# A change to a kernel

A Trainium2 kernel in raw Bass. Each change is traced through the code before it is run; then its result is given, and at the end why.

## The inputs

The reference program's inputs, by name, type and shape:

~~~text
L0_attn_x: float32 [8, 512, 128]
L0_attn_ln0_g: float32 [128]
L0_attn_ln0_b: float32 [128]
L0_attn_ln1_g: float32 [128]
L0_attn_ln1_b: float32 [128]
L0_attn_time_decay: float32 [128]
L0_attn_time_first: float32 [128]
L0_attn_tm_k: float32 [128]
L0_attn_tm_v: float32 [128]
L0_attn_tm_r: float32 [128]
L0_attn_Wk: float32 [128, 128]
L0_attn_Wv: float32 [128, 128]
L0_attn_Wr: float32 [128, 128]
L0_attn_Wo: float32 [128, 128]
L0_attn_cm_k: float32 [128]
L0_attn_cm_r: float32 [128]
L0_attn_Wck: float32 [128, 512]
L0_attn_Wcv: float32 [512, 128]
L0_attn_Wcr: float32 [128, 128]
L0_ffn_ln1_g: float32 [128]
L0_ffn_ln1_b: float32 [128]
L0_ffn_ln2_g: float32 [128]
L0_ffn_ln2_b: float32 [128]
L0_ffn_Wq: float32 [128, 128]
L0_ffn_Wk: float32 [128, 128]
L0_ffn_Wv: float32 [128, 128]
L0_ffn_Wo: float32 [128, 128]
L0_ffn_Wg: float32 [128, 8]
L0_ffn_W1: float32 [8, 128, 512]
L0_ffn_b1: float32 [8, 512]
L0_ffn_W2: float32 [8, 512, 128]
L0_ffn_b2: float32 [8, 128]
~~~

## The kernel

This version passes the check below. Parts that the changes do not touch are left out, as marked.

~~~python
from contextlib import ExitStack
import concourse.bass as bass
from concourse import mybir
F32 = mybir.dt.float32
F32R = mybir.dt.float32r
U32 = mybir.dt.uint32
ALU = mybir.AluOpType
ACT = mybir.ActivationFunctionType
AX_X = mybir.AxisListType.X
P = 128
EPS = 1e-5
VEC = ["L0_attn_ln0_g", "L0_attn_ln0_b", "L0_attn_ln1_g", "L0_attn_ln1_b", "L0_attn_time_decay",
       "L0_attn_time_first", "L0_attn_tm_k", "L0_attn_tm_v", "L0_attn_tm_r", "L0_attn_cm_k",
       "L0_attn_cm_r", "L0_ffn_ln1_g", "L0_ffn_ln1_b", "L0_ffn_ln2_g", "L0_ffn_ln2_b"]
SQUARE = ["L0_attn_Wk", "L0_attn_Wv", "L0_attn_Wr", "L0_attn_Wo", "L0_attn_Wcr",
# ... lines 16 to 18 left out
        self.sem, self.per, self.start = handle, per, start
    def at(self, b, k):
        return b * self.per + (k + self.start)
    def due(self, b, k):
        return not isinstance(b, int) or self.at(b, k) > self.start
class Chain:
    def __init__(self, engine, handle, per):
        self.engine, self.sem, self.per = engine, handle, per
# ... lines 27 to 38 left out
def build(nc, t, out):
    x = t["L0_attn_x"]
    B, T, C = x.shape
    NT = T // P
    F = t["L0_attn_Wck"].shape[1]
    NF = F // P
    E = t["L0_ffn_Wg"].shape[1]
    H, DH = 16, C // 16
    G = 4
    NG = H // G
    HW = P // G
    RS = 3 * DH
    RM = RS + 2
    SCALE = float(DH) ** -0.5
    NEG = -1e38
    assert C == P and T == 512 and E == 8 and NF == 4
    with ExitStack() as ctx:
        def sb(name, shape, dt=F32):
            return ctx.enter_context(nc.sbuf_tensor(name, shape, dt))
        def bank(name, shape):
            return ctx.enter_context(nc.psum_tensor(name, shape, F32))
        def sig(name, per=1, start=0):
            return Signal(ctx.enter_context(nc.semaphore(name)), per, start)
        def sem(name):
            return ctx.enter_context(nc.semaphore(name))
        sq = {n: sb(n, [P, C]) for n in SQUARE}
        wck = sb("wck", [P, F])
        wcv = sb("wcv", [P, NF, C])
        wg = sb("wg", [P, E])
        b2 = sb("b2", [E, C])
        w1h = sb("w1h", [P, E, F], F32R)
        w1l = sb("w1l", [P, E, F], F32R)
        w2 = sb("w2", [P, E, NF, C])
        NV = len(VEC)
        rows = sb("rows", [NV + E * NF, P])
        cols = sb("cols", [P, NV + E * NF])
        ident = sb("ident", [P, P])
        half = sb("half", [P, NT])
# ... lines 77 to 82 stand in the diff
        col = {n: cols[:, i:i + 1] for i, n in enumerate(VEC)}
        X = sb("X", [P, NT, C])
        Z0 = sb("Z0", [P, NT, C])
        ZA = sb("ZA", [P, NT, C])
        XA = sb("XA", [P, T + 1])
        D = sb("D", [P, T])
        MK = sb("MK", [P, T])
        MV = sb("MV", [P, T])
        MR = sb("MR", [P, T])
        K = sb("K", [P, T])
        V = sb("V", [P, T])
        R = sb("R", [P, T])
# ... lines 95 to 105 left out
        KK = EE
# ... lines 107 to 110 left out
        QA = sb("QA", [P, NT, H, HW])
        KA = sb("KA", [P, NT, H, HW])
        VA = sb("VA", [P, NT, H, HW])
# ... lines 114 to 122 left out
        Q2 = sb("Q2", [P, 2, T], F32R)
        PT = sb("PT", [P, 2 * G, T])
        CT = sb("CT", [P, T])
        RD = sb("RD", [P, NT, G])
        CX = sb("CX", [P, NT, H, DH])
        Z1b = sb("Z1b", [P, NT, C])
        CXT = sb("CXT", [P, T])
        Y3 = sb("Y3", [P, NT, C])
        XZ = sb("XZ", [P, NT, C])
        RES = sb("RES", [P, NT, C])
        ZM = sb("ZM", [P, NT, C])
        MT = sb("MT", [P, T])
        MH = sb("MH", [P, T], F32R)
        ML = sb("ML", [P, T], F32R)
        H1 = sb("H1", [P, 2, NF, T])
# ... lines 138 to 141 left out
        EX = sb("EX", [P, NT, E])
        PR = sb("PR", [P, NT, E])
# ... lines 144 to 146 left out
        K0 = sb("K0", [P, NT, E])
        K1 = sb("K1", [P, NT, E])
        g1 = sb("g1", [P, NT])
        g2 = sb("g2", [P, NT])
        WT = sb("WT", [P, NT, E])
        WTT = CXT[0:E, :]
        psA = bank("psA", [P, T])
# ... lines 154 to 160 stand in the diff
        s_w1 = sem("s_w1")
        s_w2 = sem("s_w2")
        s_ident = sem("s_ident")
        s_const = sem("s_const")
        s_colT = sem("s_colT")
        s_cols = sem("s_cols")
# ... lines 167 to 184 stand in the diff
        x_used = sig("x_used")
        h_stats = sig("h_stats")
        h_rstd = sig("h_rstd")
        zh_ready = sig("zh_ready")
        hd_ready = sig("hd_ready")
        hmix_ready = sig("hmix_ready", 3)
# ... lines 191 to 198 left out
        n2_ready = sig("n2_ready")
        g_ready = sig("g_ready")
        kk_ready = sig("kk_ready", NF)
# ... lines 202 to 226 stand in the diff
        def expert_chunks(s):
            if s < 6:
                return []
# ... lines 230 to 242 left out
        def chunk(ap, c):
            return ap[:, c * P:(c + 1) * P]
        def heads(ap):
            return ap.rearrange("p (c h d) -> p c h d", h=H, d=DH)
        def tokens(ap):
            return ap.rearrange("p (c n) -> p c n", c=NT)
# ... lines 249 to 267 left out
        def extras(s, *parts):
            for b, table in parts:
                if b is not None:
                    for step in table.get(s, ()):
                        step(b)
# ... lines 273 to 306 left out
        def _(pool):
# ... lines 308 to 344 left out
            def head_norm(b):
# ... lines 346 to 351 left out
                shift(b, "ZA").then_inc(hd_ready.sem, 1)
# ... lines 353 to 359 left out
            def norm_1(b):
# ... lines 361 to 364 left out
            def tail_shift(b):
                shift(b, "xc").then_inc(d_ready.sem, 1)
            def square(b):
                for f in range(NF):
                    pool.wait_ge(a_taken, use(b, f"kk{f}") + 1)
                    pool.tensor_tensor(KK[:, f, :], KK[:, f, :], KK[:, f, :], ALU.mult).then_inc(kk_ready.sem, 1)
            def norm_2(b):
# ... lines 372 to 379 left out
            def copy_q(b):
                pool.wait_ge(hi_ready.sem, hi_ready.at(b, 2))
                apart(pool)
# ... lines 383 to 390 stand in the diff
                own_c.begin(b)
                pool.wait_ge(c_stats.sem, c_stats.at(b, 1))
                apart(pool)
# ... lines 394 to 400 stand in the diff
            CORE = {12: (keep,)}
            POST = {0: (c_norm,), 3: (c_split,)}
            def turn(tail, head, core, post, slots=range(SLOTS)):
                for s in slots:
                    extras(s, (post, POST), (core, CORE), (tail, TAIL), (head, HEAD))
            over(pool, turn)
        @block.scalar
        def _(act):
            act.wait_ge(s_colT, 1)
            act.activation(cols[:, :], psA[:, 0:NV + E * NF], ACT.Copy).then_inc(s_cols, 1)
# ... lines 411 to 426 stand in the diff
                act.wait_ge(args_ready.sem, args_ready.at(b, 1))
                act.activation(EE[:, :, :], EE[:, :, :], ACT.Exp).then_inc(exps_ready.sem, 1)
            def rows_1(b):
                act.wait_ge(a_full, use(b, "xc") + 1)
                affine(XA[:, 1:T + 1], psA[:, :], "L0_attn_ln1_g", "L0_attn_ln1_b").then_inc(a_taken, 1)
            def relu(f):
                def step(b):
                    act.wait_ge(a_full, use(b, f"kk{f}") + 1)
                    act.activation(KK[:, f, :], psA[:, :], ACT.Relu).then_inc(a_taken, 1)
                return step
            def receptance(b):
                act.wait_ge(a_full, use(b, "rr") + 1)
                act.activation(RT[:, :, :], tokens(psA[:, :]), ACT.Tanh, scale=0.5).then_inc(a_taken, 1)
            def rows_2(b):
                act.wait_ge(a_full, use(b, "zh") + 1)
                affine(HT[:, :], psA[:, :], "L0_ffn_ln1_g", "L0_ffn_ln1_b").then_inc(a_taken, 1)
            def take_kt(g):
                def step(b):
                    act.wait_ge(a_full, use(b, f"kt{g}") + 1)
                    act.activation(KT[:, g, :], psA[:, :], ACT.Copy).then_inc(a_taken, 1)
                return step
            def take_v(b):
                if v_full.due(b, 0):
                    act.wait_ge(v_full.sem, v_full.at(b, 0))
# ... lines 451 to 508 stand in the diff
        @block.tensor
        def _(pe):
            pe.wait_ge(s_ident, 2)
            pe.wait_ge(s_vec, N_VEC)
            pe.transpose(psA[:, 0:NV + E * NF], rows[:, :], ident[0:NV + E * NF, 0:NV + E * NF]).then_inc(s_colT, 1)
# ... lines 514 to 516 left out
            def transposes(dst, src):
                for c in range(NT):
                    last = pe.transpose(chunk(dst, c), src[:, c, :], ident[:, :])
                return last
            def to_tokens(dst, src, w):
                for c in range(NT):
                    last = pe.matmul(chunk(dst, c), chunk(src, c), w, start=True, stop=True)
                return last
            def head_rows(b):
                pe.wait_ge(zh_ready.sem, zh_ready.at(b, 1))
# ... lines 527 to 537 stand in the diff
                to_tokens(psA, GT, sq["L0_attn_Wo"][:, :]).then_inc(a_full, 1)
            def rows_1(b):
                pe.wait_ge(za_ready.sem, za_ready.at(b, 1))
                pe.wait_ge(a_taken, use(b, "xc"))
                transposes(psA, ZA).then_inc(a_full, 1)
            def channel_mix_in(f):
                def step(b):
                    if f == 0:
                        pe.wait_ge(mix_ready.sem, mix_ready.at(b, 1))
                    pe.wait_ge(a_taken, use(b, f"kk{f}"))
                    pe.matmul(psA[:, :], chunk(wck, f), MK[:, :], start=True, stop=True).then_inc(a_full, 1)
                return step
            def receptance(b):
                pe.wait_ge(mix_ready.sem, mix_ready.at(b, 2))
                pe.wait_ge(a_taken, use(b, "rr"))
                to_tokens(psA, MR, sq["L0_attn_Wcr"][:, :]).then_inc(a_full, 1)
            def channel_mix_out():
                for c in range(NT):
                    for f in range(NF):
                        last = pe.matmul(chunk(psA, c), chunk(KK[:, f, :], c), wcv[:, f, :],
                                         start=(f == 0), stop=(f == NF - 1))
                return last
            def channel_mix(b):
# ... lines 561 to 563 left out
            def rows_2(b):
# ... lines 565 to 567 left out
            def project_k(b):
# ... lines 569 to 571 left out
            def project_q(b):
                pe.wait_ge(a_taken, use(b, "q"))
                to_tokens(psA, HT, sq["L0_ffn_Wq"][:, :]).then_inc(a_full, 1)
            def project_v(b):
                pe.wait_ge(a_taken, use(b, "v"))
                to_tokens(psA, HT, sq["L0_ffn_Wv"][:, :]).then_inc(a_full, 1)
            def turn_k(g):
                def step(b):
                    pe.wait_ge(hi_copied.sem, hi_copied.at(b, 1))
                    pe.wait_ge(a_taken, use(b, f"kt{g}"))
                    transposes(psA, KA[:, :, g * G:(g + 1) * G, :].rearrange("p c h w -> p c (h w)")).then_inc(a_full, 1)
                return step
            def turn_q(g):
                def step(b):
                    pe.wait_ge(hi_copied.sem, hi_copied.at(b, 2))
                    pe.wait_ge(a_taken, use(b, f"qt{g}"))
                    transposes(psA, QA[:, :, g * G:(g + 1) * G, :].rearrange("p c h w -> p c (h w)")).then_inc(a_full, 1)
                return step
            def score(b, g, u):
                c, j = divmod(u, G)
                n = g * NT * G + u
                if u == 0:
                    pe.wait_ge(a_taken, use(b, f"qt{g}") + 1)
                if s_taken.due(b, n - 1):
                    pe.wait_ge(s_taken.sem, s_taken.at(b, n - 1))
                r = slice(j * HW, j * HW + RS)
# ... lines 598 to 620 stand in the diff
                for j in range(G):
                    r = slice(j * HW, (j + 1) * HW)
                    last = pe.matmul(psV[r, :], VA[:, c, g * G + j, :], PT[:, (c % 2) * G + j, :],
                                     start=(c == 0), stop=(c == NT - 1))
                last.then_inc(v_full.sem, 1)
            def context(b, g):
                pe.wait_ge(ct_ready.sem, ct_ready.at(b, g + 1))
                for c in range(NT):
                    last = pe.transpose(chunk(psV, c), chunk(CT, c), ident[:, :])
# ... lines 630 to 683 stand in the diff
                    g, k = divmod(s, PER)
                    nxt = core if g + 1 < NG else tail
                    tiles = score_tiles(k) if nxt is not None else ()
                    chunks = expert_chunks(s) if post is not None else ()
# ... lines 688 to 725 stand in the diff
                if core is not None:
                    c_ctx(core)
                if post is not None:
                    for c in range(NT):
                        for f in range(NF):
                            expert(post, E - 1, c, f)
            over(pe, turn)
        @block.vector
        def _(dve):
# ... lines 735 to 752 left out
            def stats(own, src, st, mv):
                for c in range(NT):
                    last = dve.bn_stats(st[:, c, :], src[:, c, :])
# ... lines 756 to 758 left out
                for c in range(NT):
                    last = dve.bn_aggr(mv[:, c, :], st[:, c, :])
                return last
            def normed(dst, src, mv, rs):
                for c in range(NT):
                    last = dve.tensor_scalar(dst[:, c, :], src[:, c, :], mv[:, c, 0:1], rs[:, c:c + 1],
# ... lines 765 to 809 left out
            def stats_1(b):
# ... lines 811 to 814 left out
            def norm_1(b):
                dve.wait_ge(a_rstd.sem, a_rstd.at(b, 1))
                normed(ZA, Y1, mvA, rsA[:, 0, :]).then_inc(za_ready.sem, 1)
            def mixes(b):
# ... lines 819 to 821 left out
            def stats_2(b):
# ... lines 823 to 827 left out
                dve.wait_ge(a_taken, use(b, "kv") + 1)
                if kept.due(b, 0):
                    dve.wait_ge(kept.sem, kept.at(b, 0))
                dve.tensor_tensor(X1[:, :, :], RT[:, :, :], Y1[:, :, :], ALU.add).then_inc(x_used.sem, 1)
# ... lines 832 to 834 left out
            def norm_2(b):
                dve.wait_ge(a_rstd.sem, a_rstd.at(b, 2))
                normed(ZA, X1, mvA, rsA[:, 3, :]).then_inc(za_ready.sem, 1)
                normed(Z1, X1, mvA, rsA[:, 0, :]).then_inc(z1_ready.sem, 1)
            def split_k(b):
                dve.wait_ge(a_full, use(b, "k") + 1)
                dve.tensor_copy(KA[:, :, :, 0:DH].bitcast(F32R), heads(psA[:, :])).then_inc(hi_ready.sem, 1)
                dve.wait_ge(hi_ready.sem, hi_ready.at(b, 1))
# ... lines 843 to 850 stand in the diff
                dve.tensor_tensor(QA[:, :, :, 2 * DH:RS], heads(psA[:, :]), QA[:, :, :, 0:DH],
                                  ALU.subtract).then_inc(a_taken, 1)
            def take_qt(g):
                def step(b):
                    dve.wait_ge(a_full, use(b, f"qt{g}") + 1)
                    dve.tensor_copy(Q1[:, g, :], psA[:, :]).then_inc(a_taken, 1)
                return step
            def maximum(b, g, u):
                c, j = divmod(u, G)
                n = g * NT * G + u
                dve.wait_ge(s_full.sem, s_full.at(b, n + 1))
                dve.tensor_reduce(NM[:, c, g * G + j:g * G + j + 1], psS[:, n % 2, :], AX_X, ALU.max,
                                  negate=True).then_inc(s_taken.sem, 1)
            def maxima_beside_q(b, g):
                own_m.begin(b, g)
                dve.wait_ge(s_taken.sem, s_taken.at(b, (g + 1) * NT * G))
                hs = slice(g * G, (g + 1) * G)
                own_m.link(dve.tensor_copy(QA[:, :, hs, RS].bitcast(F32R), NM[:, :, hs]))
                dve.tensor_tensor(QA[:, :, hs, RS + 1], NM[:, :, hs], QA[:, :, hs, RS],
                                  ALU.subtract).then_inc(m_ready.sem, 1)
            def context_t(b, g):
                dve.wait_ge(v_full.sem, v_full.at(b, (g + 1) * NT))
                dve.tensor_copy(CT[:, :], psV[:, :]).then_inc(ct_ready.sem, 1)
            def context(b, g):
# ... lines 875 to 882 stand in the diff
                                  RD[:, :, :].unsqueeze(3).to_broadcast([P, NT, G, DH]), ALU.mult).then_inc(cx_ready.sem, 1)
                if g == NG - 1:
                    own_x.end()
# ... lines 886 to 895 stand in the diff
                normed(ZM, Y3, mvC, rsC[:, 0, :]).then_inc(zm_ready.sem, 1)
# ... lines 897 to 906 stand in the diff
                own_c.link(dve.reciprocal(g2[:, :], g1[:, :]))
                own_c.step(dve.tensor_tensor(PR[:, :, :], EX[:, :, :], bc(g2[:, :]), ALU.mult))
                own_c.wait()
                apart(dve)
                for c in range(NT):
                    last = dve.max(M8[:, c, :], PR[:, c, :])
                own_c.step(last)
                own_c.wait()
                apart(dve)
                for c in range(NT):
                    last = dve.max_index(I8[:, c, :], M8[:, c, :], PR[:, c, :])
                own_c.link(last)
                own_c.link(dve.tensor_copy(IF[:, :, :], I8[:, :, 0:2]))
                experts = iota[:, :].unsqueeze(1).to_broadcast([P, NT, E])
                dve.tensor_tensor(K0[:, :, :], experts, bc(IF[:, :, 0]), ALU.is_equal)
                own_c.link(dve.tensor_tensor(K1[:, :, :], experts, bc(IF[:, :, 1]), ALU.is_equal))
                own_c.link(dve.tensor_tensor(K0[:, :, :], K0[:, :, :], K1[:, :, :], ALU.add))
                own_c.link(dve.tensor_tensor(K1[:, :, :], PR[:, :, :], K0[:, :, :], ALU.mult))
                own_c.link(dve.tensor_reduce(g1[:, :], K1[:, :, :], AX_X, ALU.add))
# ... lines 926 to 938 stand in the diff
                    last = dve.scalar_tensor_tensor(out=RES[:, c, :], in0=chunk(psY, c), scalar=WT[:, c, e:e + 1],
                                                    in1=RES[:, c, :], op0=ALU.mult, op1=ALU.add)
# ... lines 941 to 967 stand in the diff
                                add_expert(post, e)
                if post is not None:
                    add_expert(post, E - 1)
                if isinstance(tail, int) and tail == 0:
# ... lines 972 to 991 left out
~~~

## The check

Each version is built for the chip and then run in the instruction-level simulator with its race detector on. The run must end, and the outputs must be finite and agree with the reference within bounds. A version can fail by a data race, a semaphore race, a deadlock, NaN or inf, wrong values, a read of memory that it has not written, or a refusal by the build. The simulator fills memory that was never written with NaN and refuses most reads of bytes that still belong to an earlier tile. The race detector takes semaphore waits and drains, with what follows from them, as order. Queue order serves between TensorE's matmuls and transposes, except in the row-tile case below; on another engine it does not order a compute instruction's write after an earlier compute instruction's read, whatever the distance. It also counts as data races, when nothing orders them, two engines on one PSUM bank and 32-partition quadrant, reads included; two matmuls from different row tiles of one tiling mode into one bank and quadrant; and two Pool instructions in which different Q7 cores both read or both write the same 16 partitions, the cores being counted from each operand's start partition. A wait on an engine's compute instruction covers its earlier compute instructions. Most reads of SBUF or PSUM bytes last written under another tensor's name are refused, padding included.

## Change 1, to the kernel above

~~~diff
--- before.py
+++ after.py
@@ -77,6 +77,7 @@
         iota = sb("iota", [P, E])
         idle = sb("idle", [P, 2, 16])
         idle_turn = [0, 0]
+        idle_act = sb("idle_act", [P, 1])
         idle_dve = sb("idle_dve", [P, 1])
         wdec = sb("wdec", [P, 1])
         wrow = sb("wrow", [P, T])
@@ -154,7 +155,7 @@
         psS = bank("psS", [P, 2, T])
         psT = bank("psT", [P, 2, T])
         psV = bank("psV", [P, T])
-        psH = bank("psH", [P, T])
+        psX = bank("psX", [P, T])
         psY = bank("psY", [P, T])
         s_vec = sem("s_vec")
         s_sq = sem("s_sq")
@@ -167,18 +168,18 @@
         s_dec = sem("s_dec")
         s_wrow = sem("s_wrow")
         s_w1s = sem("s_w1s")
-        USES = ["wo", "xc"] + [f"kk{f}" for f in range(NF)] + ["rr", "kv", "zh", "k", "kt0", "q", "ZA", "qt0",
-                "K", "V", "R", "kt1", "qt1", "v", "kt2", "qt2", "kt3", "qt3"]
-        HEAD_USES = [u for u in USES if u.isupper()]
+        USES = ["q2_1", "wo", "xc", "kk0", "q2_2", "kk1", "kk2", "kk3", "rr", "kv", "zh", "k", "kt0", "q2_3", "q", "ZA",
+                "qt0", "K", "V", "R", "kt1", "qt1", "q2_0", "v", "kt2", "qt2", "kt3", "qt3"]
+        def turns_late(u):
+            return -1 if u.isupper() else int(u in ("q2_1", "q2_2", "q2_3"))
         def use(b, name):
-            if name in HEAD_USES:
-                if isinstance(b, int) and b == 0:
-                    return HEAD_USES.index(name)
-                return b * len(USES) + (len(HEAD_USES) - len(USES) + USES.index(name))
-            at = USES.index(name)
-            if isinstance(b, int) and b == B - 1:
-                at -= sum(u in HEAD_USES for u in USES[:at])
-            return b * len(USES) + (len(HEAD_USES) + at)
+            late, at = turns_late(name), USES.index(name)
+            if not isinstance(b, int):
+                before = use(3, name) - 3 * len(USES)
+                return b * len(USES) + before
+            own = b + late
+            return sum(0 <= n - turns_late(u) < B and (n < own or i < at)
+                       for n in range(-1, own + 1) for i, u in enumerate(USES))
         a_full = sem("a_full")
         a_taken = sem("a_taken")
         x_in = sig("x_in", 16)
@@ -202,25 +203,24 @@
         z1_ready = sig("z1_ready")
         hi_ready = sig("hi_ready", 2)
         hi_copied = sig("hi_copied", 2)
-        NS, NX = NG * NT * G, NG * (NT * G + 1)
+        NS = NG * NT * G
         s_full = sig("s_full", NS)
         s_taken = sig("s_taken", NS)
-        t_full = sig("t_full", NX)
-        t_taken = sig("t_taken", NX)
+        t_full = sig("t_full", NS)
+        t_taken = sig("t_taken", NS)
         m_ready = sig("m_ready", NG)
         v_full = sig("v_full", NG * NT)
         c_full = sig("c_full", NG)
         ct_ready = sig("ct_ready", NG)
         cx_ready = sig("cx_ready", NG)
         kept = sig("kept")
-        NH = 6 + E * NF
-        H_CTX, H_OUT, H_ROWS, H_LOGITS, H_GATE, H_BIAS = 0, 1, 2, 3, 4 + 2 * NF, 5 + 2 * NF
-        h_full = sig("h_full", NH)
-        h_taken = sig("h_taken", NH)
+        X_CTX, X_OUT, X_ROWS, X_LOGITS, X_GATE, X_BIAS = range(6)
+        x_full = sig("x_full", 6)
+        x_taken = sig("x_taken", 6)
+        h_full = sig("h_full", E * NF)
+        h_taken = sig("h_taken", E * NF, start=1)
         y_full = sig("y_full", E)
         y_taken = sig("y_taken", E, start=1)
-        def h_use(e, f):
-            return 4 + e * NF + f + 2 * (e >= 2)
         SCORES = (2, 3, 4, 4, 3, 0, 0, 0)
         def score_tiles(k):
             return range(sum(SCORES[:k]), sum(SCORES[:k + 1]))
@@ -383,8 +383,8 @@
                 pool.tensor_copy(QA[:, :, :, DH:2 * DH], QA[:, :, :, 0:DH]).then_inc(hi_copied.sem, 1)
             def keep(b):
                 pool.wait_ge(z1_ready.sem, z1_ready.at(b, 1))
-                if h_taken.due(b - 1, H_BIAS + 1):
-                    pool.wait_ge(h_taken.sem, h_taken.at(b - 1, H_BIAS + 1))
+                if x_taken.due(b - 1, X_BIAS + 1):
+                    pool.wait_ge(x_taken.sem, x_taken.at(b - 1, X_BIAS + 1))
                 pool.tensor_tensor(XZ[:, :, :], X1[:, :, :], Z1[:, :, :], ALU.add)
                 pool.tensor_scalar(Z1b[:, :, :], Z1[:, :, :], 1.0, None, ALU.mult).then_inc(kept.sem, 1)
             def c_norm(b):
@@ -394,7 +394,7 @@
                 rstd(own_c, mvC, rsC, False).then_inc(c_rstd.sem, 1)
                 own_c.end()
             def c_split(b):
-                pool.wait_ge(h_taken.sem, h_taken.at(b, H_ROWS + 1))
+                pool.wait_ge(x_taken.sem, x_taken.at(b, X_ROWS + 1))
                 pool.tensor_tensor(ML[:, :], MT[:, :], MH[:, :].bitcast(F32), ALU.subtract).then_inc(ml_ready.sem, 1)
             HEAD = {20: (head_norm,), 24: (head_shift,), 27: (head_sigmoid,)}
             TAIL = {4: (side,), 8: (norm_1,), 10: (tail_shift,), 13: (square,), 17: (norm_2,), 20: (copy_k,), 22: (copy_q,)}
@@ -411,16 +411,19 @@
             act.wait_ge(s_cols, 1)
             act.activation(wdec[:, :], col["L0_attn_time_decay"], ACT.Exp).then_inc(s_dec, 1)
             act.wait_ge(s_const, N_CONST)
+            act.activation(idle_act[:, :], half[:, 0:1], ACT.Copy).then_inc(h_taken.sem, 1)
             def affine(dst, src, g, c):
                 return act.activation(dst, src, ACT.Identity, bias=col[c], scale=col[g])
             def head_rows(b):
                 act.wait_ge(a_full, use(b, "ZA") + 1)
                 affine(XA[:, 1:T + 1], psA[:, :], "L0_attn_ln0_g", "L0_attn_ln0_b").then_inc(a_taken, 1)
-            def head_kv(b):
+            def head_k(b):
                 act.wait_ge(a_full, use(b, "K") + 1)
                 act.activation(K[:, :], psA[:, :], ACT.Copy).then_inc(a_taken, 1)
+            def head_v(b):
                 act.wait_ge(a_full, use(b, "V") + 1)
                 act.activation(V[:, :], psA[:, :], ACT.Copy).then_inc(a_taken, 1)
+            def head_r(b):
                 act.wait_ge(a_full, use(b, "R") + 1)
                 act.activation(R[:, :], psA[:, :], ACT.Tanh, scale=0.5).then_inc(a_taken, 1)
             def wkv_exps(b):
@@ -451,58 +454,52 @@
                 act.wait_ge(a_full, use(b, "v") + 1)
                 act.activation(VA[:, :, :, 0:DH], heads(psA[:, :]), ACT.Copy).then_inc(a_taken, 1)
             def q2(b, g):
-                n = g * (NT * G + 1)
+                act.wait_ge(a_full, use(b, f"q2_{g}") + 1)
+                act.activation(Q2[:, g % 2, :], psA[:, :], ACT.Copy).then_inc(a_taken, 1)
+            def exps(b, g, c, j):
+                n = g * NT * G + c * G + j
+                if j == 0 and v_full.due(b, g * NT + c - 1):
+                    act.wait_ge(v_full.sem, v_full.at(b, g * NT + c - 1))
                 act.wait_ge(t_full.sem, t_full.at(b, n + 1))
-                act.activation(Q2[:, g % 2, :], psT[:, n % 2, :], ACT.Copy).then_inc(t_taken.sem, 1)
-            def exps(b, g, c):
-                for j in range(G):
-                    n = g * (NT * G + 1) + 1 + c * G + j
-                    if j == 0:
-                        if v_full.due(b, g * NT + c - 1):
-                            act.wait_ge(v_full.sem, v_full.at(b, g * NT + c - 1))
-                    act.wait_ge(t_full.sem, t_full.at(b, n + 1))
-                    act.activation(PT[:, (c % 2) * G + j, :], psT[:, n % 2, :], ACT.Exp,
-                                   scale=SCALE).then_inc(t_taken.sem, 1)
+                act.activation(PT[:, (c % 2) * G + j, :], psT[:, n % 2, :], ACT.Exp,
+                               scale=SCALE).then_inc(t_taken.sem, 1)
             def c_ctx(b):
-                act.wait_ge(h_full.sem, h_full.at(b, H_CTX + 1))
-                act.activation(CXT[:, :], psH[:, :], ACT.Copy).then_inc(h_taken.sem, 1)
+                act.wait_ge(x_full.sem, x_full.at(b, X_CTX + 1))
+                act.activation(CXT[:, :], psX[:, :], ACT.Copy).then_inc(x_taken.sem, 1)
             def c_norm(b):
-                act.wait_ge(h_full.sem, h_full.at(b, H_ROWS + 1))
-                affine(MH[:, :], psH[:, :], "L0_ffn_ln2_g", "L0_ffn_ln2_b")
-                affine(MT[:, :], psH[:, :], "L0_ffn_ln2_g", "L0_ffn_ln2_b").then_inc(h_taken.sem, 1)
+                act.wait_ge(x_full.sem, x_full.at(b, X_ROWS + 1))
+                affine(MH[:, :], psX[:, :], "L0_ffn_ln2_g", "L0_ffn_ln2_b")
+                affine(MT[:, :], psX[:, :], "L0_ffn_ln2_g", "L0_ffn_ln2_b").then_inc(x_taken.sem, 1)
             def c_gate(b):
-                act.wait_ge(h_taken.sem, h_taken.at(b, H_LOGITS + 1))
+                act.wait_ge(x_taken.sem, x_taken.at(b, X_LOGITS + 1))
                 act.activation(EX[:, :, :], EX[:, :, :], ACT.Exp).then_inc(ex_ready.sem, 1)
             def c_gate_t(b):
-                act.wait_ge(h_full.sem, h_full.at(b, H_GATE + 1))
-                act.activation(WTT, psH[0:E, :], ACT.Copy).then_inc(h_taken.sem, 1)
+                act.wait_ge(x_full.sem, x_full.at(b, X_GATE + 1))
+                act.activation(WTT, psX[0:E, :], ACT.Copy).then_inc(x_taken.sem, 1)
             def gelu(b, e, f):
                 if e >= 2 and f == 0:
                     act.wait_ge(y_full.sem, y_full.at(b, e - 1))
-                act.wait_ge(h_full.sem, h_full.at(b, h_use(e, f) + 1))
-                act.activation(H1[:, e % 2, f, :], psH[:, :], ACT.Gelu_apprx_tanh,
+                act.wait_ge(h_full.sem, h_full.at(b, e * NF + f + 1))
+                act.activation(H1[:, e % 2, f, :], psT[:, f % 2, :], ACT.Gelu_apprx_tanh,
                                bias=cols[:, NV + e * NF + f:NV + e * NF + f + 1]).then_inc(h_taken.sem, 1)
-            HEAD = {23: (head_rows,), 26: (head_kv,)}
-            TAIL = {0: (wkv_exps,), 10: (rows_1,), 13: (relu(0), relu(1)), 14: (relu(2), relu(3)), 15: (receptance,),
-                    19: (rows_2,), 21: (take_kt(0),), 28: (take_kt(1),), 29: (take_v,), 30: (take_kt(2),), 31: (take_kt(3),)}
-            POST = {2: (c_norm,), 8: (c_gate_t,)}
+            HEAD = {23.5: (head_rows,), 26: (head_k,), 26.5: (head_v,), 27: (head_r,)}
+            TAIL = {0: (wkv_exps,), 10: (rows_1,), 12.5: (relu(0),), 13.5: (relu(1),), 14: (relu(2),), 14.5: (relu(3),), 15: (receptance,),
+                    19: (rows_2,), 20.5: (take_kt(0),), 28: (take_kt(1),), 29.5: (take_v,), 30: (take_kt(2),), 31: (take_kt(3),)}
+            POST = {2: (c_norm,), 4: (c_gate,), 8: (c_gate_t,)}
             def turn(tail, head, core, post, slots=range(SLOTS)):
                 for s in slots:
                     g, k = divmod(s, PER)
-                    chunks = (k - NT) % 2 * 2, (k - NT) % 2 * 2 + 1
-                    if post is not None and s in (4,):
-                        c_gate(post)
-                    if k >= NT and post is not None:
-                        gelu(post, 2 * g + (k - NT) // 2, chunks[0])
-                    extras(s, (post, POST), (head, HEAD), (tail, TAIL))
-                    if k < NT and core is not None:
-                        exps(core, g, k)
-                    if k == 5:
-                        nxt = core if g + 1 < NG else tail
-                        if nxt is not None:
-                            q2(nxt, (g + 1) % NG)
-                    if k >= NT and post is not None:
-                        gelu(post, 2 * g + (k - NT) // 2, chunks[1])
+                    for i in range(2):
+                        extras(s + i / 2, (post, POST), (head, HEAD), (tail, TAIL))
+                        if k < NT and core is not None:
+                            exps(core, g, k, 2 * i)
+                            exps(core, g, k, 2 * i + 1)
+                        if k >= NT and post is not None:
+                            gelu(post, 2 * g + (k - NT) // 2, (k - NT) % 2 * 2 + i)
+                        if k == 5 and i == 0:
+                            nxt = core if g + 1 < NG else tail
+                            if nxt is not None:
+                                q2(nxt, (g + 1) % NG)
                 if core is not None:
                     c_ctx(core)
             over(act, turn)
@@ -527,11 +524,18 @@
                 if not isinstance(b, int) or b > 0:
                     pe.wait_ge(a_taken, use(b, "ZA"))
                 transposes(psA, ZA).then_inc(a_full, 1)
-            def head_kv(b):
-                for i, (u, n, m) in enumerate((("K", "L0_attn_Wk", MK), ("V", "L0_attn_Wv", MV), ("R", "L0_attn_Wr", MR))):
-                    pe.wait_ge(hmix_ready.sem, hmix_ready.at(b, i + 1))
-                    pe.wait_ge(a_taken, use(b, u))
-                    pe.matmul(psA[:, :], sq[n][:, :], m[:, :], start=True, stop=True).then_inc(a_full, 1)
+            def head_k(b):
+                pe.wait_ge(hmix_ready.sem, hmix_ready.at(b, 1))
+                pe.wait_ge(a_taken, use(b, "K"))
+                pe.matmul(psA[:, :], sq["L0_attn_Wk"][:, :], MK[:, :], start=True, stop=True).then_inc(a_full, 1)
+            def head_v(b):
+                pe.wait_ge(hmix_ready.sem, hmix_ready.at(b, 2))
+                pe.wait_ge(a_taken, use(b, "V"))
+                pe.matmul(psA[:, :], sq["L0_attn_Wv"][:, :], MV[:, :], start=True, stop=True).then_inc(a_full, 1)
+            def head_r(b):
+                pe.wait_ge(hmix_ready.sem, hmix_ready.at(b, 3))
+                pe.wait_ge(a_taken, use(b, "R"))
+                pe.matmul(psA[:, :], sq["L0_attn_Wr"][:, :], MR[:, :], start=True, stop=True).then_inc(a_full, 1)
             def time_mix_out(b):
                 pe.wait_ge(g_ready.sem, g_ready.at(b, 1))
                 pe.wait_ge(a_taken, use(b, "wo"))
@@ -598,23 +602,22 @@
                 pe.matmul(psS[:, n % 2, :], chunk(Q1[r, g, :], c), KT[r, g, :],
                           start=True, stop=True).then_inc(s_full.sem, 1)
             def q2(b, g):
-                n = g * (NT * G + 1)
                 pe.wait_ge(m_ready.sem, m_ready.at(b, g + 1))
-                if t_taken.due(b, n - 1):
-                    pe.wait_ge(t_taken.sem, t_taken.at(b, n - 1))
-                transposes(psT[:, n % 2, :], QA[:, :, g * G:(g + 1) * G, :].rearrange(
-                    "p c h w -> p c (h w)")).then_inc(t_full.sem, 1)
-            def score_t(b, g, c, j):
-                n = g * (NT * G + 1) + 1 + c * G + j
+                pe.wait_ge(a_taken, use(b, f"q2_{g}"))
+                transposes(psA, QA[:, :, g * G:(g + 1) * G, :].rearrange("p c h w -> p c (h w)")).then_inc(a_full, 1)
+            def score_t(b, post, g, c, j):
+                n = g * NT * G + c * G + j
                 if c == 0 and j == 0:
-                    pe.wait_ge(t_taken.sem, t_taken.at(b, n))
+                    pe.wait_ge(a_taken, use(b, f"q2_{g}") + 1)
+                    if post is not None and h_taken.due(post, 2 * NF * g):
+                        pe.wait_ge(h_taken.sem, h_taken.at(post, 2 * NF * g))
                 if t_taken.due(b, n - 1):
                     pe.wait_ge(t_taken.sem, t_taken.at(b, n - 1))
                 r = slice(j * HW, j * HW + RM)
                 pe.matmul(psT[:, n % 2, :], chunk(KT[r, g, :], c), Q2[r, g % 2, :],
                           start=True, stop=True).then_inc(t_full.sem, 1)
             def times_v(b, g, c):
-                pe.wait_ge(t_taken.sem, t_taken.at(b, g * (NT * G + 1) + 1 + (c + 1) * G))
+                pe.wait_ge(t_taken.sem, t_taken.at(b, g * NT * G + (c + 1) * G))
                 if c == 0:
                     if cx_ready.due(b, g):
                         pe.wait_ge(cx_ready.sem, cx_ready.at(b, g))
@@ -630,54 +633,59 @@
                 last.then_inc(c_full.sem, 1)
             def c_ctx(b):
                 pe.wait_ge(cx_ready.sem, cx_ready.at(b, NG))
-                if h_taken.due(b, H_CTX):
-                    pe.wait_ge(h_taken.sem, h_taken.at(b, H_CTX))
-                transposes(psH, CX[:, :, :, :].rearrange("p c h d -> p c (h d)")).then_inc(h_full.sem, 1)
+                if x_taken.due(b, X_CTX):
+                    pe.wait_ge(x_taken.sem, x_taken.at(b, X_CTX))
+                transposes(psX, CX[:, :, :, :].rearrange("p c h d -> p c (h d)")).then_inc(x_full.sem, 1)
             def c_out(b):
-                pe.wait_ge(h_taken.sem, h_taken.at(b, H_OUT))
-                to_tokens(psH, CXT, sq["L0_ffn_Wo"][:, :]).then_inc(h_full.sem, 1)
+                pe.wait_ge(x_taken.sem, x_taken.at(b, X_OUT))
+                to_tokens(psX, CXT, sq["L0_ffn_Wo"][:, :]).then_inc(x_full.sem, 1)
             def c_norm(b):
-                pe.wait_ge(h_taken.sem, h_taken.at(b, H_ROWS))
+                pe.wait_ge(x_taken.sem, x_taken.at(b, X_ROWS))
                 pe.wait_ge(zm_ready.sem, zm_ready.at(b, 1))
-                transposes(psH, ZM).then_inc(h_full.sem, 1)
+                transposes(psX, ZM).then_inc(x_full.sem, 1)
             def c_logits(b):
-                pe.wait_ge(h_taken.sem, h_taken.at(b, H_LOGITS))
-                for c in range(NT):
-                    last = pe.matmul(psH[:, c * E:(c + 1) * E], chunk(MT, c), wg[:, :], start=True, stop=True)
-                last.then_inc(h_full.sem, 1)
+                pe.wait_ge(x_taken.sem, x_taken.at(b, X_LOGITS))
+                for c in range(NT):
+                    last = pe.matmul(psX[:, c * E:(c + 1) * E], chunk(MT, c), wg[:, :], start=True, stop=True)
+                last.then_inc(x_full.sem, 1)
             def c_gate(b):
                 pe.wait_ge(wt_ready.sem, wt_ready.at(b, 1))
-                pe.wait_ge(h_taken.sem, h_taken.at(b, H_GATE))
-                for c in range(NT):
-                    last = pe.transpose(chunk(psH[0:E, :], c), WT[:, c, :], ident[:, :])
-                last.then_inc(h_full.sem, 1)
+                pe.wait_ge(x_taken.sem, x_taken.at(b, X_GATE))
+                for c in range(NT):
+                    last = pe.transpose(chunk(psX[0:E, :], c), WT[:, c, :], ident[:, :])
+                last.then_inc(x_full.sem, 1)
             def c_bias(b):
-                pe.wait_ge(h_taken.sem, h_taken.at(b, H_BIAS))
-                to_tokens(psH, WTT, b2[:, :]).then_inc(h_full.sem, 1)
-            def hidden(b, e, f):
-                if e == 0 and f == 0:
+                pe.wait_ge(x_taken.sem, x_taken.at(b, X_BIAS))
+                to_tokens(psX, WTT, b2[:, :]).then_inc(x_full.sem, 1)
+            def hidden(b, core, e, f):
+                n = e * NF + f
+                if n == 0:
                     pe.wait_ge(s_w1s, 1)
-                pe.wait_ge(h_taken.sem, h_taken.at(b, h_use(e, f)))
+                if n % (2 * NF) == 0 and core is not None:
+                    pe.wait_ge(t_taken.sem, t_taken.at(core, (n // (2 * NF) + 1) * NT * G))
+                elif n > 1:
+                    pe.wait_ge(h_taken.sem, h_taken.at(b, n - 1))
                 w = slice(f * P, (f + 1) * P)
-                pe.matmul(psH[:, :], w1h[:, e, w], MH[:, :], start=True, stop=False)
-                pe.matmul(psH[:, :], w1l[:, e, w], MH[:, :], start=False, stop=False)
-                if e == 0 and f == 0:
+                bank = psT[:, f % 2, :]
+                pe.matmul(bank, w1h[:, e, w], MH[:, :], start=True, stop=False)
+                pe.matmul(bank, w1l[:, e, w], MH[:, :], start=False, stop=False)
+                if n == 0:
                     pe.wait_ge(ml_ready.sem, ml_ready.at(b, 1))
-                pe.matmul(psH[:, :], w1h[:, e, w], ML[:, :], start=False, stop=True).then_inc(h_full.sem, 1)
+                pe.matmul(bank, w1h[:, e, w], ML[:, :], start=False, stop=True).then_inc(h_full.sem, 1)
             def expert(b, e, c, f):
                 if c == 0 and f == 0:
                     pe.wait_ge(s_w2, 16)
-                    pe.wait_ge(h_taken.sem, h_taken.at(b, h_use(e, NF - 1) + 1))
+                    pe.wait_ge(h_taken.sem, h_taken.at(b, (e + 1) * NF))
                     pe.wait_ge(y_taken.sem, y_taken.at(b, e))
                 last = pe.matmul(chunk(psY, c), chunk(H1[:, e % 2, f, :], c), w2[:, e, f, :],
                                  start=(f == 0), stop=(f == NF - 1))
                 if c == NT - 1 and f == NF - 1:
                     last.then_inc(y_full.sem, 1)
-            HEAD = {23: (head_rows,), 26: (head_kv,)}
-            TAIL = {7: (time_mix_out,), 10: (rows_1,), 13: (channel_mix_in(0), channel_mix_in(1)),
-                    14: (channel_mix_in(2), channel_mix_in(3)), 15: (receptance,), 16: (channel_mix,), 19: (rows_2,),
-                    20: (project_k,), 21: (turn_k(0),), 22: (project_q,), 24: (turn_q(0),), 28: (turn_k(1), turn_q(1)),
-                    29: (project_v,), 30: (turn_k(2), turn_q(2)), 31: (turn_k(3), turn_q(3))}
+            HEAD = {23.5: (head_rows,), 26: (head_k,), 26.5: (head_v,), 27: (head_r,)}
+            TAIL = {7: (time_mix_out,), 10: (rows_1,), 12.5: (channel_mix_in(0),), 13.5: (channel_mix_in(1),),
+                    14: (channel_mix_in(2),), 14.5: (channel_mix_in(3),), 15: (receptance,), 16: (channel_mix,), 19: (rows_2,),
+                    20: (project_k,), 20.5: (turn_k(0),), 22: (project_q,), 24: (turn_q(0),), 28: (turn_k(1),), 29: (turn_q(1),),
+                    29.5: (project_v,), 30: (turn_k(2),), 30.5: (turn_q(2),), 31: (turn_k(3),), 31.5: (turn_q(3),)}
             POST = {0: (c_out,), 2: (c_norm,), 3: (c_logits,), 8: (c_gate,), 9: (c_bias,)}
             def turn(tail, head, core, post, slots=range(SLOTS)):
                 for s in slots:
@@ -688,38 +696,39 @@
                     early = [(e, c) for e, c in chunks if c == NT - 1 or s == SLOTS - 1]
                     late = [(e, c) for e, c in chunks if c == 0 or s == SLOTS - 2]
                     mid = [(e, c) for e, c in chunks if (e, c) not in early + late]
-                    if k < NT or post is None:
-                        extras(s, (post, POST), (head, HEAD), (tail, TAIL))
                     for e, c in early:
                         for f in range(NF):
                             expert(post, e, c, f)
-                    if k == NT and core is not None:
-                        times_v(core, g, NT - 1)
-                    if k == 5 and nxt is not None:
-                        q2(nxt, (g + 1) % NG)
+                    extras(s, (post, POST), (head, HEAD), (tail, TAIL))
                     if k < NT:
                         for j in range(G):
                             if core is not None:
-                                score_t(core, g, k, j)
+                                score_t(core, post, g, k, j)
                             if j >= G - len(tiles):
                                 score(nxt, (g + 1) % NG, tiles[j - G + len(tiles)])
                             for e, c in mid:
                                 expert(post, e, c, j)
                             if k and j == 1 and core is not None:
                                 times_v(core, g, k - 1)
-                    elif post is not None:
-                        hidden(post, 2 * g + (k - NT) // 2, (k - NT) % 2 * 2)
-                    if k >= NT:
+                            if j == 1:
+                                extras(s + 0.5, (post, POST), (head, HEAD), (tail, TAIL))
+                    else:
+                        if k == NT and core is not None:
+                            times_v(core, g, NT - 1)
+                        if k == 5 and nxt is not None:
+                            q2(nxt, (g + 1) % NG)
+                        if post is not None:
+                            hidden(post, core, 2 * g + (k - NT) // 2, (k - NT) % 2 * 2)
                         for u in tiles:
                             score(nxt, (g + 1) % NG, u)
                         for e, c in mid:
                             for f in range(NF):
                                 expert(post, e, c, f)
-                    if k == 5 and core is not None:
-                        context(core, g)
-                    if k >= NT and post is not None:
-                        extras(s, (post, POST), (head, HEAD), (tail, TAIL))
-                        hidden(post, 2 * g + (k - NT) // 2, (k - NT) % 2 * 2 + 1)
+                        extras(s + 0.5, (post, POST), (head, HEAD), (tail, TAIL))
+                        if post is not None:
+                            hidden(post, core, 2 * g + (k - NT) // 2, (k - NT) % 2 * 2 + 1)
+                        if k == 5 and core is not None:
+                            context(core, g)
                     for e, c in late:
                         for f in range(NF):
                             expert(post, e, c, f)
@@ -843,8 +852,6 @@
                 dve.tensor_tensor(KA[:, :, :, DH:2 * DH], heads(psA[:, :]), KA[:, :, :, 0:DH],
                                   ALU.subtract).then_inc(a_taken, 1)
             def split_q(b):
-                if t_full.due(b - 1, (NG - 1) * (NT * G + 1) + 1):
-                    dve.wait_ge(t_full.sem, t_full.at(b - 1, (NG - 1) * (NT * G + 1) + 1))
                 dve.wait_ge(a_full, use(b, "q") + 1)
                 dve.tensor_copy(QA[:, :, :, 0:DH].bitcast(F32R), heads(psA[:, :])).then_inc(hi_ready.sem, 1)
                 dve.wait_ge(hi_ready.sem, hi_ready.at(b, 2))
@@ -875,8 +882,8 @@
                 dve.wait_ge(c_full.sem, c_full.at(b, g + 1))
                 if g == 0:
                     own_x.begin(b)
-                    if h_full.due(b - 1, H_CTX + 1):
-                        dve.wait_ge(h_full.sem, h_full.at(b - 1, H_CTX + 1))
+                    if x_full.due(b - 1, X_CTX + 1):
+                        dve.wait_ge(x_full.sem, x_full.at(b - 1, X_CTX + 1))
                 ctx4 = psV[:, :].rearrange("p (c j w) -> p c j w", c=NT, w=HW)
                 own_x.link(dve.reciprocal(RD[:, :, :], ctx4[:, :, :, DH]))
                 dve.tensor_tensor(CX[:, :, g * G:(g + 1) * G, :], ctx4[:, :, :, 0:DH],
@@ -886,10 +893,10 @@
             def c_ctx(b):
                 own_c.begin(b)
                 dve.wait_ge(kept.sem, kept.at(b, 1))
-                dve.wait_ge(h_full.sem, h_full.at(b, H_OUT + 1))
-                dve.tensor_tensor(XZ[:, :, :], tokens(psH[:, :]), XZ[:, :, :], ALU.add)
-                dve.tensor_tensor(Y3[:, :, :], tokens(psH[:, :]), Z1b[:, :, :], ALU.add).then_inc(h_taken.sem, 1)
-                dve.wait_ge(h_taken.sem, h_taken.at(b, H_OUT + 1))
+                dve.wait_ge(x_full.sem, x_full.at(b, X_OUT + 1))
+                dve.tensor_tensor(XZ[:, :, :], tokens(psX[:, :]), XZ[:, :, :], ALU.add)
+                dve.tensor_tensor(Y3[:, :, :], tokens(psX[:, :]), Z1b[:, :, :], ALU.add).then_inc(x_taken.sem, 1)
+                dve.wait_ge(x_taken.sem, x_taken.at(b, X_OUT + 1))
                 stats(own_c, Y3, stC, mvC).then_inc(c_stats.sem, 1)
             def c_norm(b):
                 dve.wait_ge(c_rstd.sem, c_rstd.at(b, 1))
@@ -897,10 +904,10 @@
             def bc(v):
                 return v.unsqueeze(2).to_broadcast([P, NT, E])
             def c_gate(b):
-                dve.wait_ge(h_full.sem, h_full.at(b, H_LOGITS + 1))
-                logits = psH[:, 0:NT * E].rearrange("p (c e) -> p c e", e=E)
+                dve.wait_ge(x_full.sem, x_full.at(b, X_LOGITS + 1))
+                logits = psX[:, 0:NT * E].rearrange("p (c e) -> p c e", e=E)
                 own_c.link(dve.tensor_reduce(g1[:, :], logits, AX_X, ALU.max))
-                dve.tensor_tensor(EX[:, :, :], logits, bc(g1[:, :]), ALU.subtract).then_inc(h_taken.sem, 1)
+                dve.tensor_tensor(EX[:, :, :], logits, bc(g1[:, :]), ALU.subtract).then_inc(x_taken.sem, 1)
             def c_top(b):
                 dve.wait_ge(ex_ready.sem, ex_ready.at(b, 1))
                 own_c.link(dve.tensor_reduce(g1[:, :], EX[:, :, :], AX_X, ALU.add))
@@ -926,13 +933,13 @@
                 own_c.link(dve.reciprocal(g2[:, :], g1[:, :]))
                 dve.tensor_tensor(WT[:, :, :], K1[:, :, :], bc(g2[:, :]), ALU.mult).then_inc(wt_ready.sem, 1)
             def c_bias(b):
-                dve.wait_ge(h_full.sem, h_full.at(b, H_BIAS + 1))
+                dve.wait_ge(x_full.sem, x_full.at(b, X_BIAS + 1))
                 dve.wait_ge(out_done.sem, out_done.at(b, 0))
-                dve.tensor_tensor(RES[:, :, :], tokens(psH[:, :]), XZ[:, :, :], ALU.add).then_inc(h_taken.sem, 1)
+                dve.tensor_tensor(RES[:, :, :], tokens(psX[:, :]), XZ[:, :, :], ALU.add).then_inc(x_taken.sem, 1)
             def add_expert(b, e):
                 dve.wait_ge(y_full.sem, y_full.at(b, e + 1))
                 if e == 0:
-                    dve.wait_ge(h_taken.sem, h_taken.at(b, H_BIAS + 1))
+                    dve.wait_ge(x_taken.sem, x_taken.at(b, X_BIAS + 1))
                 else:
                     dve.wait_ge(y_taken.sem, y_taken.at(b, e))
                 for c in range(NT):
@@ -941,27 +948,30 @@
                 last.then_inc(y_taken.sem, 1)
                 if e == E - 1:
                     own_c.end()
-            HEAD = {20: (head_stats,), 22: (head_norm,), 25: (head_mixes,), 28: (wkv_args,)}
-            TAIL = {4: (wkv_scans,), 5: (wkv_out,), 8: (stats_1,), 9: (norm_1,), 12: (mixes,), 17: (stats_2,), 18: (norm_2,),
-                    20: (split_k,), 22: (split_q,), 24: (take_qt(0),), 28: (take_qt(1),), 30: (take_qt(2),), 31: (take_qt(3),)}
-            POST = {0: (c_ctx,), 1: (c_norm,), 3: (c_gate,), 4: (c_top,), 9: (c_bias,)}
+            HEAD = {20.5: (head_stats,), 23: (head_norm,), 25: (head_mixes,), 28.5: (wkv_args,)}
+            TAIL = {4.5: (wkv_scans,), 5: (wkv_out,), 8: (stats_1,), 9: (norm_1,), 12.5: (mixes,), 17: (stats_2,), 18: (norm_2,),
+                    20.5: (split_k,), 22: (split_q,), 24: (take_qt(0),), 29: (take_qt(1),), 30.5: (take_qt(2),), 31.5: (take_qt(3),)}
+            POST = {0: (c_ctx,), 1.5: (c_norm,), 3: (c_gate,), 4.5: (c_top,), 9: (c_bias,)}
             def turn(tail, head, core, post, slots=range(SLOTS)):
                 for s in slots:
                     g, k = divmod(s, PER)
                     nxt = core if g + 1 < NG else tail
-                    if k != NT:
-                        extras(s, (post, POST), (tail, TAIL), (head, HEAD))
+                    tiles = score_tiles(k) if nxt is not None else ()
                     if k == 5 and core is not None:
                         context_t(core, g)
-                    if nxt is not None:
-                        for u in score_tiles(k):
-                            maximum(nxt, (g + 1) % NG, u)
-                        if k == 4:
-                            maxima_beside_q(nxt, (g + 1) % NG)
-                    if k == NT:
-                        extras(s, (post, POST), (tail, TAIL), (head, HEAD))
+                    extras(s, (post, POST), (tail, TAIL), (head, HEAD))
+                    for u in tiles[:len(tiles) // 2]:
+                        maximum(nxt, (g + 1) % NG, u)
+                    if k < NT:
+                        extras(s + 0.5, (post, POST), (tail, TAIL), (head, HEAD))
+                    for u in tiles[len(tiles) // 2:]:
+                        maximum(nxt, (g + 1) % NG, u)
+                    if k == NT and nxt is not None:
+                        maxima_beside_q(nxt, (g + 1) % NG)
                     if k == 6 and core is not None:
                         context(core, g)
+                    if k >= NT:
+                        extras(s + 0.5, (post, POST), (tail, TAIL), (head, HEAD))
                     if post is not None:
                         for e, c in expert_chunks(s):
                             if c == NT - 1:
~~~

### Trace

1. Hunks in order.
   - SBUF gains `idle_act` [P,1].
   - PSUM: `psH` becomes `psX`.
   - `USES` gains `q2_0`..`q2_3` (28 names), and `use` is rewritten.
   - Signals: `t_full`/`t_taken` go to 64 per batch. `x_full`/`x_taken` (6) are new. `h_full`/`h_taken` become 32, with `h_taken` start 1.
   - Pool `keep` and `c_split` wait on `x_taken`.
   - ACT: one idle increment, split head steps, `q2` from psA, `exps` per j, `gelu` from `psT[:, f % 2]`.
   - PE: split head steps, `q2` into psA, `hidden` into psT, `c_*` into psX, and a new slot order with half slots.
   - DVE: `split_q` loses its `t_full` wait. `c_*` read psX, and the slot order changes.

2. Banks: psA 1, psS 2, psT 2, psV 1, psX 1, psY 1 make 8, and the Trainium skill's PSUM page gives 8 banks of 2 KiB. `idle_act` adds 4 bytes before padding. It reads `half` after `s_const`, SBUF to SBUF on ScalarE, which is legal.

3. Does PE issue psA uses in `USES` order?
   - q2_1 slot 5, wo 7, xc 10, kk0 12.5, q2_2 13, kk1 13.5, kk2 14, kk3 14.5, rr 15, kv 16, zh 19, k 20.
   - kt0 20.5, q2_3 21, q 22, ZA 23.5, qt0 24, K 26, V 26.5, R 27, kt1 28.
   - qt1 29, then q2_0 later in slot 29, since `extras(s` precedes `q2(nxt`. Then v 29.5, kt2 30, qt2 30.5, kt3 31, qt3 31.5.
   - This is exactly the list.

4. Numbers of `use`. Turn -1 holds 4 head uses, turn 0 holds 25 (no late q2), and each full later turn holds 28, so 28n+1 uses precede turn n for n ≥ 1. `use(0, "q2_1")` has own = 1 and gives 29, the right count. `use(0, "ZA")` is 0. A symbolic `q2_1` gives 28b+29, the same formula. For late names `use(3, ...)` counts batch 4, so it needs B > 4 if a symbolic loop exists. B is 8 by the shape of `L0_attn_x`, so no fault follows; `over` is not printed. The last turn lacks heads, and the `< B` test drops them for integer b.

5. Do half-slot keys get looked up? ACT calls `extras(s + i / 2`, where 4.0 finds key 4. PE calls `s + 0.5` in both branches, at j == 1 outside the core test. DVE calls it for k < NT and for k >= NT. Pool keys are whole. No step is lost.

6. psT, scores then hidden. At k = 4, n = 8g. With a core, `hidden` waits for `t_taken.at(core, (g+1)*16)`, so all 16 exps of g have read both banks. For n = 8g+1 the bank is 1, covered by that same PE wait. For n = 8g+2 the wait is `h_taken.at(b, n - 1)`: value 32b+n, meaning n-1 gelus plus the idle one, so gelu n-2 on that bank is finished.

7. psT with core None. For n = 0 and n = 1 no psT wait is printed. Could gelu 30 or 31 of the previous batch still be reading? The end of the previous turn issues `expert(post, E - 1, ...)`, whose c = 0, f = 0 step waits for `h_taken.at(b, 32)` on the same queue. The final exps were waited for by `times_v(core, 3, 3)`. For n = 8, `elif n > 1` applies. Both banks are free.

8. psT, hidden then scores. `score_t` at c = j = 0 waits for `h_taken.at(post, 8g)`, so all earlier gelus are done. At post = 0, g = 0, no gelu came before. j = 1 writes bank 1 under the same cover. For j = 2 in bank 0, `t_taken.at(b, n - 1)` orders it behind the exp of n-2, so two row tiles are never unordered in one bank, which the skill's PSUM page lists as an error.

9. `split_q` lost its wait. Which read of QA did it protect? `q2(b-1, 3)` on PE. That is now use q2_3, before q in the list, and DVE still waits for `a_full, use(b, "q") + 1`. PE matmuls complete in program order by the skill's TensorE page, so the read is over. `maxima_beside_q(core, 3)` is in slot 20, earlier on DVE than slot 22. The tail's write for g = 0 in slot 28 follows `take_qt(0)`, whose a_full wait covers `turn_q(0)`.

10. Q2. ACT writes `Q2[:, g % 2]` after a_full of q2_g, which lies behind the `score_t` reads of g-2 on PE. `score_t` waits for a_taken q2_g + 1 before reading. KT and Q1 rows for the new batch are filled behind later a_full values than the core's reads.

11. psX. CTX waits for 6b, OUT 6b+1, and so on to BIAS 6b+5. Takers are ACT, DVE, ACT, DVE, ACT, DVE, each incrementing on its last read. `keep` waits for `x_taken.at(b - 1, 6)` = 6b, past the last XZ read. WTT aliases CXT: ACT's next CXT write waits for x_full CTX, which is behind `c_bias` on PE.

12. H1. `gelu` e >= 2, f = 0 waits for `y_full.at(b, e - 1)`, expert e-2 done. For e = 0 and 1 the h_full wait lies behind the previous batch's experts. PT: j = 0 waits for `v_full` g*4+c-1, so `times_v` c-2 has read those four slices, and j = 1 to 3 follow that wait.

13. Deadlock, slot 13: PE needs kk0 taken (ACT 12.5), then q2_2, then hidden 10. ACT does gelu 10, takes q2_2, then relu(1). PE issues kk1 before hidden 11, matching ACT's order. kk0 needs `mixes`, DVE 12.5, after the slot 12 maxima whose scores PE issues before `extras(12.5)`. No cycle.

14. Deadlock, slots 20 and 21: `turn_k(0)` at 20.5 needs Pool `copy_k` (20), which needs DVE `split_k` (20.5), which needs project_k (20) and the slot 20 maxima. PE issues both earlier. q2_3 needs m_ready from DVE slot 20.

15. Deadlock, slots 26 to 31: ACT takes K, runs exps 0 and 1, then V. PE issues K, scores 0 and 1, `times_v`, V. In 29, qt1 is taken by DVE after `context_t`, whose v_full came in PE slot 28. Then q2_0, hidden, v. In 31, `take_qt(3)` precedes `add_expert`, and PE issues qt3 before the closing expert E-1. `context` on PE ends slot 29, and DVE's is in 30. No ring closes.

16. Slot 0 and turn end: PE `c_ctx` waits for cx_ready of DVE slot 30. Expert 7 waits for gelu 31, which ACT does before its `c_ctx`. `c_out` then waits for x_taken. DVE `c_norm` at 1.5 needs Pool's slot 0 only, and PE reads ZM in slot 2. ACT `c_gate` at 4 precedes DVE `c_top` at 4.5. The bodies of `expert_chunks`, `over` and `side` are left out, and the verdict does not rest on them.

17. Weighing: no fault was found. The riskiest new access is `hidden` writing the psT banks that `exps` read. It is closed by `pe.wait_ge(t_taken.sem, t_taken.at(core, (n // (2 * NF) + 1) * NT * G))`, and in the other direction by the `h_taken.at(post, 2 * NF * g)` wait. The residual risk lies in unprinted lines. The forecast is a pass.

Verdict before the run: it passes the check (chance of passing: 83 in 100).

### Result

The version passed the check.

## Why change 1 passed

A near version deadlocked:

~~~text
DeadlockException: Deadlock detected!
simulate(): machine quiescent with 49 timeline(s) still parked — deadlock:
  core 0 I-2041: parked on SemWait { wait: SyncWait { sync_type: semaphore, id: 112, ant_name: Some("a_taken"), wait_mode: sem_ge_imm, wait_value: Some(23), wait_reg: None }, receive_overhead_ns: 29 }
  core 0 I-231: parked on SemWait { wait: SyncWait { sync_type: semaphore, id: 126, ant_name: Some("exps_ready"), wait_mode: sem_ge_imm, wait_value: Some(2), wait_reg: None }, receive_overhead_ns: 35 }
[cut]
~~~

From that version to this one:

~~~diff
--- before.py
+++ after.py
@@ -170,5 +170,5 @@
         s_w1s = sem("s_w1s")
         USES = ["q2_1", "wo", "xc", "kk0", "q2_2", "kk1", "kk2", "kk3", "rr", "kv", "zh", "k", "kt0", "q2_3", "q", "ZA",
-                "qt0", "K", "V", "R", "kt1", "q2_0", "qt1", "v", "kt2", "qt2", "kt3", "qt3"]
+                "qt0", "K", "V", "R", "kt1", "qt1", "q2_0", "v", "kt2", "qt2", "kt3", "qt3"]
         def turns_late(u):
             return -1 if u.isupper() else int(u in ("q2_1", "q2_2", "q2_3"))
~~~

The place most easily broken is the numbering of psA uses. `use` turns a name's place in `USES` into a semaphore value, so the list must equal the order in which PE issues the fills. In slot 29 PE runs `extras(s, ...)` first, which issues `turn_q(1)`, and then `q2(nxt, (g + 1) % NG)`, so `"qt1", "q2_0"` is right.

The near version had `"q2_0", "qt1"`. There `use(0, "qt1")` counts 4 head uses of turn -1 and 19 names of turn 0 before it, `q2_0` among them: 23. `q2_0` has number 22, and PE would issue it only after `turn_q(1)`. With 22 uses taken, PE waits for the 23rd, which is the copy of a fill that stands behind that wait on its own queue. The message's I-2041, parked on `a_taken` with value 23, is likely this wait. I-231, on `exps_ready` value 2, is likely downstream: `exps_ready.at(1, 1)` is 2, an increment of the next batch.

In the printed list `qt1` is 22 and `q2_0` is 23, so both can go on. The rule comes from the code: a wait on a counter must not need a fill issued later on the waiting queue. The kernel before the change sent `q2` through psT and had no such name in `USES`.

On a chip. No chip run of this version is shown, and a pass in the simulator leaves that open.

The trace in hindsight. The forecast was right. Step 3 decided it: it ordered slot 29 as "then q2_0 later in slot 29, since `extras(s` precedes `q2(nxt`", exactly the pair that the near version swapped. Recounting gives 25 uses in turn 0, 29 for `use(0, "q2_1")`, 32b+n for the `h_taken` wait and 6b for `keep`, all as written. Steps 4 and 16 named left-out bodies (`over`, `expert_chunks`, `side`) and rested nothing on them. The passing run settles the ring checks of steps 13 to 16 for the checked shapes. Step 17 ranked the psT reuse as the riskiest access; the near run shows that the list order was at least as fragile.

To carry over. When a new user joins a shared PSUM bank whose waits are numbered from a name list, check name by name that the list equals the producer's issue order, including the order inside one slot between table steps and direct calls.
